# Order of PSUM evacuation between the Scalar and Vector engines in the node product table

A Trainium2 kernel in raw Bass, reviewed for correctness before it was run.

## The reference

~~~python
import numpy as np
import jax
import jax.numpy as jnp
def _softmax(x, axis=-1):
    return jax.nn.softmax(x, axis=axis)
def _gelu(x):
    return jax.nn.gelu(x, approximate=True)
def _silu(x):
    return jax.nn.silu(x)
def _sigmoid(x):
    return jax.nn.sigmoid(x)
def _layernorm(x, axis=-1, eps=1e-05):
    m = jnp.mean(x, axis=axis, keepdims=True)
    v = jnp.var(x, axis=axis, keepdims=True)
    return (x - m) / jnp.sqrt(v + eps)
def _scatter_add(tgt, idx, src, axis=0):
    return tgt.at[idx].add(src)
def _segment_sum(src, seg, n):
    return jax.ops.segment_sum(src, seg, n)
kernel_name = 'mk_gnn_resnorm_d1_gnn_r8_8e77fd'
def setup_inputs(seed: int=0):
    np.random.seed(seed)
    _w = jnp.asarray
    def _rec_inputs():
        import jax
        import jax.numpy as jnp
        _gk = jax.random.key(seed)
        x = -0.000202 + 1 * jax.random.normal(jax.random.fold_in(_gk, 1), (12500, 128), jnp.float32)
        _s = jax.random.randint(jax.random.fold_in(_gk, 2), (200000,), 0, 12500, jnp.int32)
        _d = jax.random.randint(jax.random.fold_in(_gk, 3), (200000,), 0, 12500, jnp.int32)
        _loop = jnp.arange(12500, dtype=jnp.int32)
        src = jnp.concatenate([_s, _d, _loop])
        dst = jnp.concatenate([_d, _s, _loop])
        _o = jnp.argsort(dst, stable=True)
        src = src[_o]
        dst = dst[_o]
        edge_attr_64 = -5.3897e-05 + 0.999841 * jax.random.normal(jax.random.fold_in(_gk, 11), (412500, 64), jnp.float32)
        return (x, src, dst, edge_attr_64)
    x, src, dst, edge_attr_64 = _rec_inputs()
    def _L0_gnn_setup():
        import jax, jax.numpy as jnp
        import numpy as np
        N, E, D, DE, H = (6250, 50000, 128, 64, 8)
        EPS = 1e-05
        SLOPE = 0.2
        key = jax.random.key(seed)
        ks = jax.random.split(key, 16)
        def lin(k, fan_in, fan_out):
            return (jax.random.normal(k, (fan_in, fan_out), jnp.float32) / np.sqrt(fan_in)).astype(jnp.float32)
        return {'node_features': jax.random.normal(ks[0], (N, D), jnp.float32), 'edge_features': jax.random.normal(ks[1], (E, DE), jnp.float32), 'Wn': lin(ks[2], D, D), 'bn': jnp.zeros((D,), jnp.float32), 'Wq': lin(ks[3], D, D), 'bq': jnp.zeros((D,), jnp.float32), 'Wk': lin(ks[4], D, D), 'bk': jnp.zeros((D,), jnp.float32), 'Wv': lin(ks[5], D, D), 'bv': jnp.zeros((D,), jnp.float32), 'We': lin(ks[6], DE, D), 'be': jnp.zeros((D,), jnp.float32), 'A1': lin(ks[7], 3 * D, D), 'b1': jnp.zeros((D,), jnp.float32), 'A2': lin(ks[8], D, H), 'b2': jnp.zeros((H,), jnp.float32), 'gamma': jnp.ones((D,), jnp.float32), 'beta': jnp.zeros((D,), jnp.float32), 'edge_index': jax.random.randint(ks[9], (2, E), 0, N, dtype=jnp.int32)}
    _L0_gnn_all = _L0_gnn_setup()
    _L0_gnn_in = {k: v for k, v in _L0_gnn_all.items() if k in ('Wn', 'bn', 'Wq', 'bq', 'Wk', 'bk', 'Wv', 'bv', 'We', 'be', 'A1', 'b1', 'A2', 'b2', 'gamma', 'beta')}
    del _L0_gnn_all
    return {'x': x, 'src': src, 'dst': dst, 'edge_attr_64': edge_attr_64, 'L0_gnn_Wn': _L0_gnn_in['Wn'], 'L0_gnn_bn': _L0_gnn_in['bn'], 'L0_gnn_Wq': _L0_gnn_in['Wq'], 'L0_gnn_bq': _L0_gnn_in['bq'], 'L0_gnn_Wk': _L0_gnn_in['Wk'], 'L0_gnn_bk': _L0_gnn_in['bk'], 'L0_gnn_Wv': _L0_gnn_in['Wv'], 'L0_gnn_bv': _L0_gnn_in['bv'], 'L0_gnn_We': _L0_gnn_in['We'], 'L0_gnn_be': _L0_gnn_in['be'], 'L0_gnn_A1': _L0_gnn_in['A1'], 'L0_gnn_b1': _L0_gnn_in['b1'], 'L0_gnn_A2': _L0_gnn_in['A2'], 'L0_gnn_b2': _L0_gnn_in['b2'], 'L0_gnn_gamma': _L0_gnn_in['gamma'], 'L0_gnn_beta': _L0_gnn_in['beta']}
def reference(x, src, dst, edge_attr_64, L0_gnn_Wn, L0_gnn_bn, L0_gnn_Wq, L0_gnn_bq, L0_gnn_Wk, L0_gnn_bk, L0_gnn_Wv, L0_gnn_bv, L0_gnn_We, L0_gnn_be, L0_gnn_A1, L0_gnn_b1, L0_gnn_A2, L0_gnn_b2, L0_gnn_gamma, L0_gnn_beta):
    import jax
    import jax.numpy as jnp
    def _L0_gnn_ref(node_features, edge_features, Wn, bn, Wq, bq, Wk, bk, Wv, bv, We, be, A1, b1, A2, b2, gamma, beta, edge_index):
        import jax, jax.numpy as jnp
        import numpy as np
        N, E, D, DE, H = (6250, 50000, 128, 64, 8)
        EPS = 1e-05
        SLOPE = 0.2
        num_nodes = node_features.shape[0]
        h = node_features @ Wn + bn
        q = node_features @ Wq + bq
        k = node_features @ Wk + bk
        v = node_features @ Wv + bv
        eh = edge_features @ We + be
        src, tgt = (edge_index[0], edge_index[1])
        attn_in = jnp.concatenate([q[src], k[tgt], eh], axis=-1)
        hmid = jax.nn.leaky_relu(attn_in @ A1 + b1, SLOPE)
        scores = jax.nn.leaky_relu(hmid @ A2 + b2, SLOPE)
        w = jax.nn.softmax(scores.mean(axis=-1), axis=0)
        out = jax.ops.segment_sum(w[:, None] * v[tgt], src, num_segments=num_nodes)
        y = h + out
        mu = y.mean(axis=-1, keepdims=True)
        var = y.var(axis=-1, keepdims=True)
        return gamma * (y - mu) / jnp.sqrt(var + EPS) + beta
    edge_index = jnp.stack([src, dst])
    x = _layernorm(x + _L0_gnn_ref(x, edge_attr_64, L0_gnn_Wn, L0_gnn_bn, L0_gnn_Wq, L0_gnn_bq, L0_gnn_Wk, L0_gnn_bk, L0_gnn_Wv, L0_gnn_bv, L0_gnn_We, L0_gnn_be, L0_gnn_A1, L0_gnn_b1, L0_gnn_A2, L0_gnn_b2, L0_gnn_gamma, L0_gnn_beta, edge_index), axis=-1)
    return x
_drawn_inputs = setup_inputs
def setup_inputs(seed=0):
    import zlib
    import numpy as np
    out = dict(_drawn_inputs(seed))
    spreads = {'L0_gnn_bn': (0.0, 0.1),
     'L0_gnn_bq': (0.0, 0.8),
     'L0_gnn_bk': (0.0, 0.8),
     'L0_gnn_bv': (0.0, 2.0),
     'L0_gnn_be': (0.0, 0.8),
     'L0_gnn_b1': (0.0, 0.8),
     'L0_gnn_b2': (0.0, 0.8),
     'L0_gnn_gamma': (1.0, 0.2),
     'L0_gnn_beta': (0.0, 0.1)}
    factors = {'edge_attr_64': 55.476,
     'L0_gnn_Wq': 64.0,
     'L0_gnn_Wk': 58.138,
     'L0_gnn_Wv': 64.0,
     'L0_gnn_We': 56.515,
     'L0_gnn_A1': 55.839,
     'L0_gnn_A2': 53.817}
    for name, (base, spread) in spreads.items():
        noise = np.random.default_rng([zlib.crc32(name.encode()), seed]).standard_normal(out[name].shape)
        drawn = base * np.exp(spread * noise) if base else spread * noise
        out[name] = jnp.asarray(drawn.astype(out[name].dtype))
    for name, factor in factors.items():
        out[name] = (out[name] * factor).astype(out[name].dtype)
    return out
~~~

## The kernel before

This version failed with a data race:

~~~text
PsumBankConflict: PSUM bank conflict (core 0): DVE READ(banks) and the earlier Activation READ(banks) both use PSUM bank 0, partitions 0-31, and nothing orders them: the earlier instruction is Activation instruction #14 and engine DVE is only synchronized with Activation instructions through #13. Two engines may not access one 2048-byte PSUM bank within the same 32-partition quadrant at the same time, reads included and whether or not their bytes overlap (here partitions 0-127 on Activation and 0-127 on DVE): the bank is one single-ported RAM per partition and the hardware does not arbitrate. On trn2 the NEFF runs to completion and NRT reports TRAINIUM_NC_ERROR_TYPE_PSUM_COLLISION (NRT_EXEC_COMPLETED_WITH_ERR, code 1004), a colliding read can return corrupted data and a colliding Activation or DVE write is mostly dropped; measured for every pairing of a PE write, an Activation read or write and a DVE read or write in one block, clean across quadrants and across banks. Order the two with a semaphore wait, or put them on different banks. (neuron-cc's scheduler fences such pairs, in a pass concourse does not run; Tile serializes the accesses to each PSUM bank.)
Prior Instruction I-3883 : ACT TensorCopy out=[dt.float32@hidden_set:[[2048, 128], [1, 512]]] in=[dt.float32@banks_set:[[4096, 128], [256, 4], [1, 128]]]  update:S[source_products_copied]++1
[cut]
~~~

Parts that the change does not touch are left out, as marked.

~~~python
from contextlib import ExitStack
import numpy as np
import concourse.bass as bass
from concourse import mybir
F32 = mybir.dt.float32
BF16 = mybir.dt.bfloat16
I32 = mybir.dt.int32
ALU = mybir.AluOpType
ACT = mybir.ActivationFunctionType
AX_X = mybir.AxisListType.X
RED = bass.bass_isa.ReduceOp
P = 128
GROUP = 512
TILES = GROUP // P
PAIR = 2 * GROUP
PT = PAIR // P
CHUNK = 4
WIDE = 3
EXTRA = 1
QUAD = 4
SLOPE = 0.2
EPS = 1e-5
MORE = 256
KEY = 8192.0
OUT_MORE = P
BLOCK_LAG = 3
XA = 3
TURN_PAIRS = 8
LAST_PAIRS = 3
RING = 2 * TURN_PAIRS
SRC_RING = 3
def largest_divisor(n, most):
    return max(d for d in range(1, most + 1) if n % d == 0)
def over_pairs(eng, pairs, blocks, pair_step, node_step):
# ... lines 35 to 54 left out
    for u in range(LAST_PAIRS):
        pair_step(u + TURN_PAIRS * turns, u % 2, u // 2 + halves * turns, u, turns)
def wait(eng, sem, value):
    if not isinstance(value, int) or value > 0:
        eng.wait_ge(sem, value)
def build(nc, x_rows, x_blocks, x_chunks, edges, src_ring, dst_pairs, dst_spans, src_tiles, dst_tiles, wqT, wkT, weT, wv, wn,
          bn, bq, bk, bv, be, A1, b1, A2, b2, gamma, beta, out, n_edges):
    n_pad, D = x_rows.shape
    H = A2.shape[1]
    DE = weT.shape[1]
# ... lines 65 to 69 left out
    CW = CHUNK * P
# ... lines 71 to 78 left out
    pq_dram = nc.dram_tensor("pq_dram", (n_pad, D), F32).ap()
    y_dram = nc.dram_tensor("y_dram", (n_pad + P, D), F32).ap()
    span_dram = nc.dram_tensor("span_dram", (info_parts * info_cols, 2), I32).ap()
    with ExitStack() as ctx:
        def sb(name, shape, dt):
            return ctx.enter_context(nc.sbuf_tensor(name, shape, dt))
        def ps(name, shape, dt):
            return ctx.enter_context(nc.psum_tensor(name, shape, dt))
        def sem(name):
            return ctx.enter_context(nc.semaphore(name))
        pk = sb("pk", [P, blocks + EXTRA, 3, P], BF16)
        xa = sb("xa", [P, XA, CW], F32)
        pk_rest = sb("pk_rest", [P, WIDE, CW], F32)
        w_in = sb("w_in", [P, 2, P], F32)
        we_in = sb("we_in", [P, 2, P], F32)
# ... lines 94 to 152 left out
        zeros_f = sloped[0:1, :, :].rearrange("a h n -> a (h n)")[:, 0:groups]
        pq_sb = hidden[:, 0:WIDE, :].rearrange("p w (j d) -> p w j d", j=CHUNK)
        xt = xa[:, 0:2, :]
        nonzero = rows[:, :, :, :].rearrange("p r k n -> p (r k n)").bitcast(BF16)[:, 0:tiles]
# ... lines 157 to 163 left out
        node_ps = banks[:, 7, :]
        wide = [banks[:, 2 * i:2 * i + 2, :].rearrange("p b (j t d) -> p (b j) t d", j=2, t=2) for i in range(WIDE)]
        fold_ps, bias_ps = banks[:, 6, :], banks[:, 7, 0:1]
        s_weights = sem("weights_loaded")
# ... lines 168 to 196 left out
        s_added = sem("rows_added")
        s_pq = sem("source_products_copied")
        s_pq_out = [sem(f"source_products_stored{i}") for i in range(WIDE)]
        s_edge_used = sem("edges_used")
        s_onehot = sem("onehot_ready")
# ... lines 202 to 250 left out
        EDGE_WEIGHTS, NODE_WEIGHTS = 3 + QUAD, 6
# ... lines 252 to 267 left out
            return info_of(eng, g, 1, blocks // EXTRA + 1), info_of(eng, g, 2, groups * (blocks // EXTRA + 1))
        def row_of(eng, t, b, s):
            eng.dma_start(t[:, :], b.rearrange("(a n) -> a n", a=1).to_broadcast([P, b.shape[0]])).then_inc(s, 16)
        SPAN_STEPS = 2 * info_cols + 5
        halves = (0, tiles // 2), (tiles // 2, tiles)
        MADE = 7
        def pq_stored(eng):
            for n in range(WIDE):
                eng.wait_ge(s_pq_out[n], 16 * ((chunks - n + WIDE - 1) // WIDE))
        block = ctx.enter_context(nc.Block())
        @block.sync
        def _(sp):
            sp.dma_start(w_in[:, 0, :], wqT).then_inc(s_first, 16)
            sp.dma_start(a1_in[:, :, :], A1.rearrange("(c p) n -> p c n", p=P)).then_inc(s_first, 16)
            def src_load(m, slot):
                sp.dma_start(src_i[:, slot, :], src_ring[bass.ds(m, 1), :, :].rearrange("a p n -> (a p) n")).then_inc(
                    s_src[slot], 16)
            src_load(0, 0)
            def products_out(c):
                sp.wait_ge(s_pq, c + 1)
                sp.dma_start(pq_dram[c * CW:(c + 1) * CW, :].rearrange("(j p) d -> p j d", p=P),
                             pq_sb[:, c % WIDE, :, :]).then_inc(s_pq_out[c % WIDE], 16)
            def table_step(c):
                wait(sp, s_table, c - XA + 1)
                sp.dma_start(xa[:, c % XA, :], x_chunks[c, :, :]).then_inc(s_xa[c % XA], 16)
                if c >= XA:
                    products_out(c - XA)
                if c == 1:
                    sp.dma_start(span_in, dst_spans).then_inc(s_span_in, 16)
                if c == info_cols + 4:
                    sp.wait_ge(s_span, SPAN_STEPS)
                    sp.dma_start(span_dram.rearrange("(p g) c -> p (g c)", p=info_parts),
                                 spans[:, 6:8, :].rearrange("p a b -> p (a b)")).then_inc(s_span_out, 16)
                if c == info_cols + 6:
                    sp.wait_ge(s_span_out, 16)
                    sp.dma_start(span_row, span_dram[0:groups, :].rearrange("(a g) c -> a g c", a=1)).then_inc(
                        s_span_row, 16)
            for c in range(chunks):
                table_step(c)
            for c in range(chunks - XA, chunks):
                products_out(c)
            for m in range(1, SRC_RING):
                src_load(m, m)
            sp.dma_start(wv_sb[:, :], wv).then_inc(s_late, 16)
            sp.dma_start(wn_sb[:, :], wn).then_inc(s_late, 16)
            for t, b in ((bv_row, bv), (bn_row, bn), (gamma_row, gamma), (beta_row, beta)):
                row_of(sp, t, b, s_late)
            def pair_step(q, slot, turn):
                wait(sp, s_hidden, 2 * q - 3)
                sp.dma_start(dst_b[:, slot, :],
                             dst_pairs[bass.ds(q, 1), :].to_broadcast([P, PAIR])).then_inc(s_dst[slot], 16)
                wait(sp, s_edge_used, q - 1)
                sp.dma_start(edge[:, slot, :], edges[bass.ds(q, 1), :, :].rearrange("a p n -> (a p) n")).then_inc(
                    s_edge[slot], 16)
            def node_step(i, u):
                if u == 1 and valid(i):
                    wait(sp, s_node_h, i)
                    sp.dma_start(node_x[:, :], x_blocks[bass.ds(i, 1), :, :].rearrange("a p n -> (a p) n")).then_inc(
                        s_node_x, 16)
                if u == 1 and valid(i - 1):
                    wait(sp, s_node_t, 4 * (i - 1))
                    sp.dma_start(node_r[:, :],
                                 x_row_blocks[bass.ds(i - 1, 1), :, :].rearrange("a p n -> (a p) n")).then_inc(
                        s_node_r, 16)
                if u == 0 and valid(i - 2):
                    wait(sp, s_node_y, i - 1)
                    sp.dma_start(y_blocks[bass.ds(i - 2, 1), :, :].rearrange("a p n -> (a p) n"),
                                 node_y[:, :]).then_inc(s_node_y_out, 16)
                if u == 0 and valid(i - 3):
                    wait(sp, s_node_o, i - 2)
                    sp.dma_start(out_blocks[bass.ds(i - 3, 1), :, :].rearrange("a p n -> (a p) n"),
                                 node_o[:, :]).then_inc(s_node_out, 16)
            def turn(i, w, nodes):
                for u in range(TURN_PAIRS):
                    pair_step(u + TURN_PAIRS * i, u % 2, u // 2 + TURN_PAIRS // 2 * i)
                    if nodes:
                        node_step(TURN_PAIRS // 2 * (i - 1) + u // 2, u % 2)
                    if u == 1 and (not isinstance(i, int) or 0 < i < turns - 1):
                        sp.wait_ge(s_added, RING * i)
                        src_load(i + SRC_RING - 1, (w + SRC_RING - 1) % SRC_RING)
            def three_turns(j, nodes):
                for w in range(SRC_RING):
                    turn(SRC_RING * j + w, w, nodes)
            threes = turns // SRC_RING
            halves_of_three = TURN_PAIRS // 2 * SRC_RING
            with_nodes = -(-(blocks + BLOCK_LAG + TURN_PAIRS // 2) // halves_of_three)
            full = (blocks + TURN_PAIRS // 2) // halves_of_three
            for w in range(SRC_RING):
                turn(w, w, w > 0)
            with sp.Fori(1, full) as j:
                three_turns(j, True)
            for j in range(full, with_nodes):
                three_turns(j, True)
            with sp.Fori(with_nodes, threes) as j:
                three_turns(j, False)
            for w in range(turns - SRC_RING * threes):
                turn(SRC_RING * threes + w, w, False)
            for u in range(LAST_PAIRS):
                pair_step(u + TURN_PAIRS * turns, u % 2, u // 2 + TURN_PAIRS // 2 * turns)
            sp.wait_ge(s_left, 1)
            left = sp.value_load(count_i[0:1, 0:1], min_val=1, max_val=tiles)
            with sp.Fori(0, left) as i:
                sp.wait_ge(s_seg_tile, i + 1)
                sp.sem_inc(s_passed, 1)
                t = sp.value_load(tile_i[0:1, 0:1], min_val=0, max_val=tiles - 1)
                with nc.allow_non_contiguous_dma(reason="one index per partition"):
                    sp.dma_start(seg_col[:, 1:2], dst_tiles[bass.ds(t, 1), :].rearrange("a p -> p a")).then_inc(
                        s_seg_dst, 16)
                    sp.dma_start(seg_col[:, 0:1], src_tiles[bass.ds(t, 1), :].rearrange("a p -> p a")).then_inc(
                        s_seg_src, 16)
                sp.dma_start(seg_row[:, :], src_tiles[bass.ds(t, 1), :].to_broadcast([P, P])).then_inc(s_seg_row, 16)
            sp.wait_ge(s_node_out, 16 * blocks)
            sp.wait_ge(s_seg_out, 16 * left)
            sp.sem_inc(s_passed, 1)
        @block.gpsimd
        def _(pool):
            pool.iota(iota_i[:, :], [[P, P]], base=0, channel_multiplier=1).then_inc(s_iota, 1)
            pool.iota(row_i[:, :], [[1, P]], base=0, channel_multiplier=0).then_inc(s_iota, 1)
            pool.memset(ones_f[:, :], 1.0).then_inc(s_const, 1)
            pool.memset(ident[:, :], 0.0).then_inc(s_const, 1)
            pool.memset(ones_b[:, :], 1.0).then_inc(s_const, 1)
            pool.wait_ge(s_const, 3)
            pool.affine_select(out=ident[:, :], in_=ident[:, :], compare_op=ALU.not_equal, fill=1.0, base=0,
                               pattern=[[-1, P]], channel_multiplier=1).then_inc(s_const, 1)
            pool.affine_select(out=before[:, :], in_=ones_f[:, :], compare_op=ALU.is_gt, fill=0.0, base=0,
                               pattern=[[-1, P]], channel_multiplier=1).then_inc(s_const, 1)
            pool.memset(key[:, :], 0.0).then_inc(s_const, 1)
            pool.memset(flag[:, :], 0.0).then_inc(s_const, 1)
            def gather(to, source, at, s):
                pool.indirect_dma_start(to, None, source, bass.IndirectOffsetOnAxis(at, 0)).then_inc(s, 16)
            pool.wait_ge(s_src[0], 16)
            for r in range(RING):
                for k in range(TILES):
                    at = r * TILES + k
                    gather(rows[:, r, k, :], x_rows, src_i[:, 0, at:at + 1], s_rows[r])
            def turn(i, w, later, of=RING):
                pool.wait_ge(s_src[w], 16 * (i // SRC_RING + 1) if isinstance(i, int) else later)
                for r in range(of):
                    pool.wait_ge(s_added, RING * i + r - RING + 1)
                    pool.sem_inc(s_passed, 1)
                    for k in range(TILES):
                        at = r * TILES + k
                        gather(rows[:, r, k, :], pq_dram, src_i[:, w, at:at + 1], s_rows[r])
            pq_stored(pool)
            for w in range(1, SRC_RING):
                turn(w, w, None)
            threes = turns // SRC_RING
            with pool.Fori(1, threes) as j:
                for w in range(SRC_RING):
                    turn(SRC_RING * j + w, w, 16 * j + 16)
            for i in range(SRC_RING * threes, turns):
                turn(i, i % SRC_RING, None)
            turn(turns, turns % SRC_RING, None, 2 * LAST_PAIRS)
            pool.wait_ge(s_soft, 2)
            pool.partition_all_reduce(cols[:, 1:2], cols[:, 0:1], P, RED.max).then_inc(s_max, 1)
            pool.wait_ge(s_counts, 4)
            pool.partition_all_reduce(cols[:, 7:8], cols[:, 6:7], P, RED.add).then_inc(s_counts, 1)
            pool.wait_ge(s_left, 1)
            pool.wait_ge(s_y_init, 16)
            pool.wait_ge(s_node_y_out, 16 * blocks)
            pool.wait_ge(s_node_out, 16 * blocks)
            left = pool.value_load(count_i[0:1, 0:1], min_val=1, max_val=tiles)
            with pool.Fori(0, left) as i:
                pool.wait_ge(s_seg_key, 2 * i + 3)
                pool.sem_inc(s_passed, 1)
                pool.partition_all_reduce(cols[:, 9:10], cols[:, 8:9], P, RED.max).then_inc(s_seg_max, 1)
                pool.wait_ge(s_seg_dst, 16 * i + 16)
                pool.sem_inc(s_passed, 1)
                pool.indirect_dma_start(seg_x[:, :], None, x_rows,
                                        bass.IndirectOffsetOnAxis(seg_col[:, 1:2], 0)).then_inc(s_seg_x, 16)
                pool.wait_ge(s_seg_src, 16 * i + 16)
                pool.sem_inc(s_passed, 1)
                pool.indirect_dma_start(seg_y[:, :], None, y_dram,
                                        bass.IndirectOffsetOnAxis(seg_col[:, 0:1], 0)).then_inc(s_seg_y, 16)
                pool.indirect_dma_start(seg_xs[:, :], None, x_rows,
                                        bass.IndirectOffsetOnAxis(seg_col[:, 0:1], 0)).then_inc(s_seg_xs, 16)
                pool.wait_ge(s_seg, 10 * i + 10)
                pool.sem_inc(s_passed, 1)
                pool.indirect_dma_start(y_dram, bass.IndirectOffsetOnAxis(seg_to[:, 0:1], 0), seg_y[:, :],
                                        None).then_inc(s_seg_y_out, 16)
                pool.wait_ge(s_seg_ln, 11 * i + 11)
                pool.sem_inc(s_passed, 1)
                pool.indirect_dma_start(out, bass.IndirectOffsetOnAxis(seg_to[:, 0:1], 0), seg_o[:, :],
                                        None).then_inc(s_seg_out, 16)
                pool.wait_ge(s_seg_y_out, 16 * i + 16)
                pool.wait_ge(s_seg_out, 16 * i + 16)
        @block.scalar
        def _(act):
            act.dma_start(w_in[:, 1, :], wkT).then_inc(s_first, 16)
            for n, b in enumerate((bq, bk, be, b1)):
                act.dma_start(bcols[:, n:n + 1], b.rearrange("(p a) -> p a", a=1)).then_inc(s_bias, 16)
            act.dma_start(we_in[:, 0, 0:DE], weT).then_inc(s_weights, 16)
            act.dma_start(we_in[:, 1, DE:P], weT).then_inc(s_weights, 16)
            act.dma_start(a2_sb[:, :], A2).then_inc(s_weights, 16)
            act.wait_ge(s_b2_zero, 1)
            for j in range(QUAD):
                act.dma_start(b2_cols[32 * j:32 * j + H, 0:1], b2.rearrange("(p a) -> p a", a=1)).then_inc(
                    s_weights, 16)
            def middle(c):
                act.wait_ge(s_pk_rest, c + 1)
                act.copy(pk[:, c * CHUNK:(c + 1) * CHUNK, 1, :],
                         pk_rest[:, c % WIDE, :].rearrange("p (j d) -> p j d", j=CHUNK)).then_inc(s_pk_mid, 1)
            def table_step(c):
                act.wait_ge(s_table, c + 1)
                act.copy(pk[:, c * CHUNK:(c + 1) * CHUNK, 0, :], wide[c % WIDE][:, :, 1, :]).then_inc(s_pk_hi, 1)
                wait(act, s_pq_out[c % WIDE], 16 * (c // WIDE))
                act.copy(pq_sb[:, c % WIDE, :, :], wide[c % WIDE][:, :, 0, :]).then_inc(s_pq, 1)
                if c > 0:
                    middle(c - 1)
            for c in range(chunks):
                table_step(c)
            middle(chunks - 1)
            act.wait_ge(s_bias_col, 1)
            act.wait_ge(s_late, 16 * NODE_WEIGHTS)
            act.dma_start(y_dram[n_pad:n_pad + P, :], bn_row[:, :]).then_inc(s_y_init, 16)
            def heads_slope(quad, slot):
                act.wait_ge(s_heads, QUAD * quad + QUAD if not isinstance(quad, int) else
                            min(QUAD * quad + QUAD, groups))
                wait(act, s_head_l, quad)
                act.activation(head_s[:, :], heads[slot], ACT.Identity, bias=b2_cols[:, 1:2],
                               scale=SLOPE).then_inc(s_head_s, 1)
            def pair_step(q, slot, turn, u, i):
                for h in range(2):
                    g = 2 * q + h
                    if isinstance(g, int) and g < RING:
                        act.wait_ge(s_turned_x, g + 1)
                        wait(act, s_added, g - 1)
                        act.copy(xt[:, h, :], node_ps).then_inc(s_xt, 1)
                    act.wait_ge(s_added, g + 1)
                    wait(act, s_hidden, g - 1)
                    act.activation(sloped[:, h, :], pre[2 * slot + h], ACT.Identity, bias=bias_col[:, 1:2],
                                   scale=SLOPE).then_inc(s_sloped, 1)
                if slot == 0 and (not isinstance(q, int) or q > 0):
                    heads_slope(quad_of(q, u, i) - 1, quad_slot(q, u, 1))
            def node_step(i, u):
                n, b = (1, i - 1) if u == 0 else (0, i)
                if valid(b):
                    act.wait_ge(s_node_m[n], b + 1)
                    act.activation(node_m[:, n, 2:3], node_m[:, n, 1:2], ACT.Sqrt, bias=cols[:, 12:13]).then_inc(
                        s_node_sd[n], 1)
            over_pairs(act, pairs, blocks, pair_step, node_step)
            heads_slope(quads - 1, (quads - 1) % 2)
            act.wait_ge(s_soft, 3)
            for n, (a, b) in enumerate(halves):
                act.activation(score[:, a:b], score[:, a:b], ACT.Exp, bias=cols[:, 2:3], scale=1.0 / H,
                               accum_out=cols[:, 13 + n:14 + n]).then_inc(s_exp, 1)
            act.wait_ge(s_left, 1)
            left = act.value_load(count_i[0:1, 0:1], min_val=1, max_val=tiles)
            with act.Fori(0, left) as i:
                for n in range(2):
                    act.wait_ge(s_seg_ln, 11 * i + (2, 9)[n])
                    act.activation(seg_m[:, n, 2:3], seg_m[:, n, 1:2], ACT.Sqrt, bias=cols[:, 12:13]).then_inc(
                        s_seg_sd, 1)
        @block.tensor
        def _(pe):
            fold = fold_ps.rearrange("p (c n) -> p c n", c=4)
            pe.wait_ge(s_first, 48)
            for n in range(2):
                last = pe.matmul(fold[:, n, :], w_in[:, n, :], a1_in[:, n, :], start=True, stop=True)
            last.then_inc(s_fold, 1)
            def table_step(c):
                pe.wait_ge(s_xa[c % XA], 16 * (c // XA + 1))
                if c == 0:
                    pe.wait_ge(s_folded, 1)
                wait(pe, s_pk_rest, c - WIDE + 1)
                wait(pe, s_pq, c - WIDE + 1)
                for j in range(CHUNK):
                    last = pe.matmul(wide[c % WIDE][:, j, :, :].rearrange("p t d -> p (t d)"),
                                     xa[:, c % XA, j * P:(j + 1) * P],
                                     w_fold[:, 0:2, :].rearrange("p t d -> p (t d)"), start=True, stop=True)
                last.then_inc(s_table, 1)
                if c == info_cols:
                    pe.wait_ge(s_bias, 64)
                    for n in range(3):
                        pe.matmul(bias_ps, a1_in[:, n, :], bcols[:, n:n + 1], start=(n == 0), stop=(n == 2))
                    pe.wait_ge(s_weights, 16 * EDGE_WEIGHTS)
                    pe.wait_ge(s_cast, 2)
                    pe.matmul(fold[:, 2, :], we_in[:, 0, :], a1_in[:, 2, :], start=True, stop=True)
                    pe.matmul(fold[:, 3, :], we_in[:, 1, :], a1_in[:, 2, :], start=True, stop=True).then_inc(s_fold, 1)
            for c in range(chunks):
                table_step(c)
            pe.wait_ge(s_pk_lo, chunks)
            pe.wait_ge(s_pk_mid, chunks)
            pe.wait_ge(s_pk_hi, chunks)
            pe.wait_ge(s_const, MADE)
            pe.wait_ge(s_pq, chunks)
            pe.wait_ge(s_wide_a2, 2 + QUAD)
            pe.wait_ge(s_folded, 3)
            pe.wait_ge(s_info, 8)
            pe.sem_inc(s_extra_used, 1)
            flat = pk[:, :, :, :].rearrange("p b c n -> p (b c n)")
            def score_mm(g, j, quad, slot, last=False):
                pe.wait_ge(s_hidden, g + 1)
                if j == 0:
                    wait(pe, s_head_l, quad - 1)
                pe.matmul(heads[slot], a2_wide[:, j, :], hidden[:, j, :], start=(j == 0), stop=(j == QUAD - 1 or last),
                          skip_group_check=True).then_inc(s_heads, 1)
            def heads_turn(quad):
                pe.wait_ge(s_head_l, quad + 1)
                wait(pe, s_score, quad)
                for k in range(TILES):
                    last = pe.transpose(turned[:, k * P:(k + 1) * P], head_l[:, k * P:(k + 1) * P], ident[:, :])
                last.then_inc(s_head_t, 1)
            def add_rows(q, h, slot, u, i):
                pe.wait_ge(s_rows[2 * u + h], 64 * (i + 1))
                for k in range(TILES):
                    last = pe.matmul(pre[2 * slot + h][:, k * P:(k + 1) * P], rows[:, 2 * u + h, k, :], ident[:, :],
                                     is_transpose=True, start=False, stop=(k == TILES - 1), skip_group_check=True)
                last.then_inc(s_added, 1)
            def turn_early(g):
                pe.wait_ge(s_rows[g], 64)
                wait(pe, s_xt, g)
                for k in range(TILES):
                    last = pe.transpose(node_ps[:, k * P:(k + 1) * P], rows[:, g, k, :], ident[:, :])
                last.then_inc(s_turned_x, 1)
            def add_early(g, h, slot):
                pe.wait_ge(s_xt, g + 1)
                pe.matmul(pre[2 * slot + h], w_fold[:, 0, :], xt[:, h, :], start=False, stop=True,
                          skip_group_check=True).then_inc(s_added, 1)
            def pair_step(q, slot, turn, u, i):
                for h in range(2):
                    g = 2 * q + h
                    to = pre[2 * slot + h]
                    early = isinstance(g, int) and g < RING
                    if early:
                        turn_early(g)
                    if h == 0:
                        pe.wait_ge(s_edge[slot], 16 * (turn + 1))
                    wait(pe, s_hidden, g - QUAD + 1)
                    product = pe.matmul(to, w_fold[:, 2 + h, :], edge[:, slot, :], start=True, stop=False,
                                        skip_group_check=True)
                    if h == 1:
                        product.then_inc(s_edge_used, 1)
                    else:
                        word = word_of(pe, g)
                    first, more = window_of(word, h)
                    pe.wait_ge(s_onehot, g + 1)
                    for c in range(3):
                        last = pe.matmul(to, flat[:, bass.ds(first * (3 * P) + c * P, P)], onehot[:, h, :],
                                         start=False, stop=False, skip_group_check=True)
                    last.then_inc(s_onehot_used, 1)
                    with pe.If(more > 0):
                        n_extra, n_before = rounds_of(pe, g)
                        with pe.Fori(0, n_extra) as r:
                            pe.wait_ge(s_extra, n_before + r + 1)
                            done = (first + r * EXTRA).with_bounds(min_val=0, max_val=blocks - 1)
                            for w in range(EXTRA):
                                for c in range(3):
                                    at = done * (3 * P) + (1 + w) * 3 * P + c * P
                                    last = pe.matmul(to, flat[:, bass.ds(at, P)], extra[:, w, :],
                                                     start=False, stop=False, skip_group_check=True)
                            last.then_inc(s_extra_used, 1)
                    if early:
                        add_early(g, h, slot)
                    else:
                        add_rows(q, h, slot, u, i)
                    if h == 1:
                        score_mm(2 * q, 2 * slot, quad_of(q, u, i), quad_slot(q, u, 0))
                        if slot == 1 and (not isinstance(q, int) or q > 1):
                            heads_turn(quad_of(q, u, i) - 1)
                    elif not isinstance(q, int) or q > 0:
                        back = 1 - slot
                        score_mm(2 * q - 1, 2 * (1 - slot) + 1, quad_of(q, u, i) - back, quad_slot(q, u, back))
            def node_step(i, u):
                if u == 0 and valid(i):
                    if isinstance(i, int) and i == 0:
                        pe.wait_ge(s_late, 16 * NODE_WEIGHTS)
                    pe.wait_ge(s_node_x, 16 * (i + 1))
                    wait(pe, s_node_y, i)
                    pe.matmul(node_ps[:, 0:P], node_x[:, :], wn_sb[:, :], start=True, stop=True).then_inc(s_node_h, 1)
            over_pairs(pe, pairs, blocks, pair_step, node_step)
            score_mm(groups - 1, (groups - 1) % QUAD, quads - 1, (quads - 1) % 2, True)
            heads_turn(quads - 2)
            heads_turn(quads - 1)
            pe.wait_ge(s_exp, 2)
            pe.matmul(pre[0][:, 0:1], ones_f[:, :], cols[:, 13:14], start=True, stop=False)
            pe.matmul(pre[0][:, 0:1], ones_f[:, :], cols[:, 14:15], start=False, stop=True).then_inc(s_total, 1)
            pe.wait_ge(s_soft, 5)
            for c in range(key_cols):
                last = pe.matmul(pre[1][0:key_parts, c:c + 1], nonzero[:, c * key_parts:(c + 1) * key_parts],
                                 ones_b[:, :], start=True, stop=True)
            last.then_inc(s_counts, 1)
            pe.wait_ge(s_left, 1)
            left = pe.value_load(count_i[0:1, 0:1], min_val=1, max_val=tiles)
            with pe.Fori(0, left) as i:
                pe.wait_ge(s_seg_x, 16 * i + 16)
                pe.wait_ge(s_seg, 10 * i + 3)
                pe.matmul(pre[0][:, 0:P], seg_x[:, :], seg_w[:, :], start=True, stop=True).then_inc(s_seg_mm, 1)
                pe.wait_ge(s_seg, 10 * i + 4)
                pe.matmul(pre[0][:, P:2 * P], seg_t[:, :], wv_sb[:, :], start=True, stop=False)
                pe.matmul(pre[0][:, P:2 * P], seg_w[:, :], bv_row[:, :], start=False, stop=True).then_inc(s_seg_mm, 1)
        @block.vector
        def _(dve):
            dve.memset(b2_cols[:, :], 0.0).then_inc(s_b2_zero, 1)
            dve.memset(a2_wide[:, :, :], 0.0).then_inc(s_wide_a2, 1)
            dve.memset(we_in[:, 0, DE:P], 0.0).then_inc(s_cast, 1)
            dve.memset(we_in[:, 1, 0:DE], 0.0).then_inc(s_cast, 1)
            dve.wait_ge(s_iota, 2)
            dve.tensor_copy(iota_f[:, :], iota_i[:, :]).then_inc(s_cast, 1)
            dve.memset(cols[:, 12:13], EPS).then_inc(s_cast, 1)
            dve.memset(zeros_f, 0.0).then_inc(s_zeros, 1)
            dve.wait_ge(s_fold, 1)
            fold = fold_ps.rearrange("p (c n) -> p c n", c=4)
            dve.tensor_copy(w_fold[:, 0:2, :], fold[:, 0:2, :]).then_inc(s_folded, 1)
            sv = span_in.rearrange("p (g n) -> p g n", g=info_cols)
            def low(c):
                dve.wait_ge(s_pk_mid, c + 1)
                dve.tensor_tensor(pk[:, c * CHUNK:(c + 1) * CHUNK, 2, :],
                                  pk_rest[:, c % WIDE, :].rearrange("p (j d) -> p j d", j=CHUNK),
                                  pk[:, c * CHUNK:(c + 1) * CHUNK, 1, :], ALU.subtract).then_inc(s_pk_lo, 1)
            def table_step(c):
                dve.wait_ge(s_pk_hi, c + 1)
                dve.tensor_tensor(pk_rest[:, c % WIDE, :].rearrange("p (j d) -> p j d", j=CHUNK),
                                  wide[c % WIDE][:, :, 1, :],
                                  pk[:, c * CHUNK:(c + 1) * CHUNK, 0, :], ALU.subtract).then_inc(s_pk_rest, 1)
                if c > 0:
# ... lines 684 to 740 left out
            INFO_STEPS = rounds, rounds_before, words, double_words
# ... lines 742 to 754 left out
            def windows(q, slot, turn, h, word, part):
# ... lines 756 to 758 left out
                    if h == 0:
                        dve.wait_ge(s_dst[slot], 16 * (turn + 1))
                    wait(dve, s_onehot_used, g - 1)
                    dve.tensor_scalar(onehot[:, h, :], dst, iota_f[:, bass.ds(first, 1)], None,
                                      ALU.is_equal).then_inc(s_onehot, 1)
# ... lines 764 to 773 left out
            def relu(g, h, j):
                dve.wait_ge(s_sloped, g + 1)
                wait(dve, s_heads, g - QUAD + 1)
                dve.scalar_tensor_tensor(out=hidden[:, j, :], in0=pre[j], scalar=bias_col[:, 0:1],
                                         in1=sloped[:, h, :], op0=ALU.add, op1=ALU.max).then_inc(s_hidden, 1)
            def heads_relu(quad, slot):
                dve.wait_ge(s_head_s, quad + 1)
                wait(dve, s_head_t, quad)
                dve.scalar_tensor_tensor(out=head_l[:, :], in0=heads[slot], scalar=b2_cols[:, 0:1], in1=head_s[:, :],
                                         op0=ALU.add, op1=ALU.max).then_inc(s_head_l, 1)
# ... lines 784 to 810 left out
            def node_step(i, u):
                if u == 0 and valid(i - 1):
                    b = i - 1
                    inverse(0, b)
                    wait(dve, s_node_o, b)
                    dve.tensor_scalar(node_t[:, :], node_y[:, :], node_m[:, 0, 0:1], node_m[:, 0, 3:4], ALU.subtract,
                                      ALU.mult).then_inc(s_node_t, 1)
# ... lines 818 to 825 left out
                if u == 1 and valid(i - 1):
                    b = i - 1
                    inverse(1, b)
                    wait(dve, s_node_out, 16 * b)
                    dve.tensor_scalar(node_o[:, :], node_t[:, :], node_m[:, 1, 0:1], node_m[:, 1, 3:4], ALU.subtract,
                                      ALU.mult).then_inc(s_node_o, 1)
                if u == 1 and valid(i):
                    if isinstance(i, int) and i == 0:
                        dve.wait_ge(s_late, 16 * NODE_WEIGHTS)
                    dve.wait_ge(s_node_h, i + 1)
                    wait(dve, s_node_y_out, 16 * i)
                    dve.tensor_tensor(node_y[:, :], node_ps[:, 0:P], bn_row[:, :], ALU.add).then_inc(s_node_y, 1)
                    moments(0, i, node_y, lambda: dve.wait_ge(s_node_y, i + 1))
# ... lines 839 to 942 left out
_ROWS = ("x_rows", "x_blocks", "x_chunks", "edges", "src_ring", "dst_pairs", "dst_spans", "src_tiles", "dst_tiles", "wqT", "wkT",
# ... lines 944 to 972 left out
def kernel(**inputs):
# ... lines 974 to 978 left out
    args = [nc.dram_tensor(k, a.shape, mybir.dt.from_np(a.dtype), kind="ExternalInput").ap() for k, a in arrays.items()]
    rows = arrays["in_x_rows_dram"].shape[0] + OUT_MORE
    out = nc.dram_tensor("out_0_dram", (rows, d), F32, kind="ExternalOutput").ap()
# ... lines 982 to 985 left out
~~~

## The change

The table phase multiplies each 512-node chunk by both folded weight matrices and leaves the two products side by side in a pair of PSUM banks. ScalarE and VectorE evacuate them: the destination product is split into three bf16 parts for one-hot matmuls, and the source product goes to DRAM as fp32 for later gathers. The change moves ScalarE's copy of the source product from `table_step(c)` into `middle(c)`, behind the wait for VectorE's remainder. The three reads of a chunk's banks then run one after another, while ScalarE starts the next chunk's high part in between.

~~~diff
--- before.py
+++ after.py
@@ -464,15 +464,15 @@
                 act.dma_start(b2_cols[32 * j:32 * j + H, 0:1], b2.rearrange("(p a) -> p a", a=1)).then_inc(
                     s_weights, 16)
             def middle(c):
                 act.wait_ge(s_pk_rest, c + 1)
+                wait(act, s_pq_out[c % WIDE], 16 * (c // WIDE))
+                act.copy(pq_sb[:, c % WIDE, :, :], wide[c % WIDE][:, :, 0, :]).then_inc(s_pq, 1)
                 act.copy(pk[:, c * CHUNK:(c + 1) * CHUNK, 1, :],
                          pk_rest[:, c % WIDE, :].rearrange("p (j d) -> p j d", j=CHUNK)).then_inc(s_pk_mid, 1)
             def table_step(c):
                 act.wait_ge(s_table, c + 1)
                 act.copy(pk[:, c * CHUNK:(c + 1) * CHUNK, 0, :], wide[c % WIDE][:, :, 1, :]).then_inc(s_pk_hi, 1)
-                wait(act, s_pq_out[c % WIDE], 16 * (c // WIDE))
-                act.copy(pq_sb[:, c % WIDE, :, :], wide[c % WIDE][:, :, 0, :]).then_inc(s_pq, 1)
                 if c > 0:
                     middle(c - 1)
             for c in range(chunks):
                 table_step(c)
~~~

## The check

The check is the build for the chip, then a run in the instruction-level simulator with its race detector on. The run must end, and the outputs must be finite and agree with the reference within bounds. The ways it can end:

A. it passes
B. a data race: two accesses to the same memory (SBUF, PSUM or DRAM) that nothing orders, a PSUM bank conflict among them
C. a semaphore race: a wait that different increments can meet, or an increment or clear that is not ordered with a wait and can change what the wait sees
D. deadlock or hang: instructions wait on each other for ever, whether the build finds the cycle, the simulator stops, or the run times out
E. NaN or inf turns up in an output or on the way
F. wrong values: finite, but they differ from the reference by more than the check allows
G. a read of memory that was never written or still holds another tile's data, or an access out of bounds
H. the build refuses the kernel: no space, an operand or instruction that the hardware rules do not allow, or a check of the builder such as low-precision accumulation
I. the chip stops the program with an error

## The review, before the run

**PSUM banks 0-5 (`wide`), the highest risk.** Chunk c uses banks 2(c%3) and 2(c%3)+1. The PSUM page of the Trainium skill says that two engines on one bank and quadrant collide even when both only read, so every pair must be ordered.
- PE write to ScalarE high copy: `act.wait_ge(s_table, c + 1)`.
- High copy to VectorE remainder: `dve.wait_ge(s_pk_hi, c + 1)`.
- Remainder to ScalarE source copy: the moved copy now follows `act.wait_ge(s_pk_rest, c + 1)`. In the old order it was Activation instruction #14, directly after the high copy (#13) that released VectorE. That is the reported pair, and it is now ordered.
- Source copy to the PE write of chunk c+3: PE waits for `s_pk_rest` and `s_pq` at (c+3)-3+1 = c+1. This covers all three readers, the high copy transitively.
- ScalarE's high copy of c+1 may overlap VectorE's remainder of c. Neighbouring chunks never share a bank with `WIDE = 3`.

**Hand-over to the main phase.** `pre` and `heads` appear to reuse these banks. PE first waits for `s_pk_lo`, `s_pk_mid`, `s_pk_hi` and `s_pq` at `chunks`. The final `middle(chunks - 1)` supplies the last `s_pq`, so increments still number `chunks`.

**`pq_sb`.** The wait `s_pq_out[c % WIDE] >= 16 * (c // WIDE)` moved together with the copy. Slot c%3 has been stored exactly c//3 times before chunk c, and only one store per slot is in flight. SP stores after `s_pq >= c + 1`. The Pool gather waits for every store through `pq_stored`.

**Deadlock.** `s_pq` for chunk c now comes in ScalarE's step c+1.
- SP at step c wants `s_pq >= c-2`, which is `middle(c-3)` inside ScalarE step c-2. That needs PE chunk c-2, whose `xa` load SP issued two steps earlier, and VectorE's remainder c-3.
- `middle(c)` waits for the store of c-3, issued in SP step c. The last one, for chunk `chunks-1`, needs the store of `chunks-4`, issued in SP step `chunks-1`.
- PE chunk c needs `s_pq >= c-2`, which depends on PE chunk c-2 at the latest. There is no cycle.
- At `c == info_cols + 4` SP blocks on `s_span` after issuing `xa` for that chunk and the store of `info_cols + 1`. VectorE can still finish step `info_cols + 4`, including `low`, as before the change.
- VectorE's wait for `span_row` is not shown. It would deadlock only if it stood before the remainder of chunk `info_cols + 3`, three steps ahead of SP's load.

**`pk_rest`.** VectorE overwrites slot c%3 at c+3, after `low(c)` has waited for `s_pk_mid >= c+1`.

**Main loop, unchanged.** `pre` runs PE, `s_added`, ScalarE, `s_sloped`, VectorE, `s_hidden`, PE at g-4. `heads` runs through `s_heads`, `s_head_s` and `s_head_l`. Bank 7 is passed by `s_turned_x` and `s_xt` for the first 16 groups, then by `s_node_h` and `s_node_y`. All are chained. The last two `heads_turn` calls and the final short quad match 806 groups.

**Values and build.** The copy has the same operands, shapes and dtypes, so the arithmetic is unchanged. The earlier version already built and reached simulation. With weights scaled by about 55 the softmax is nearly one-hot, and fp32 rounding is far below the expected gap between top scores.

**Least trust.** `pq_sb` aliases `hidden[:, 0:WIDE, :]`. The first 16 groups use rows gathered before `pq_stored(pool)`, so that wait does not protect VectorE's first `relu` writes from SP stores still reading `hidden`. A wait of VectorE's own for the stores would protect them. `pq_stored(eng)` takes an engine, which suggests such a call in the omitted VectorE lines, but it cannot be confirmed. The old run stopped at chunk 0, so nothing later is proven by that run.

A 0.74, B 0.12, C 0.02, D 0.04, E 0.01, F 0.04, G 0.02, H 0.005, I 0.005.
Forecast: A.

## The result

The version failed with a data race.

~~~text
RaceCondition: Single-core race (core 0)
WRITE(pk_rest) without proper synchronization with prior op READ(pk_rest) which is DVE instruction #13, but this WRITE is only synchronized with DVE instructions through #12.
Prior Instruction I-14691 : DVE TensorTensor wait:S[pk_mid_made]>=1 out=[dt.bfloat16@pk_set+256:[[38784, 128], [384, 4], [1, 128]]] in=[dt.float32@pk_rest_set:[[1536, 128], [1, 512]], dt.bfloat16@pk_set+128:[[38784, 128], [384, 4], [1, 128]]] op=AluOpType.subtract  update:S[pk_low_made]++1
Current Instruction I-14701 : DVE TensorTensor wait:S[pk_high_made]>=4 out=[dt.float32@pk_rest_set:[[1536, 128], [1, 512]]] in=[dt.float32@banks_set+128:[[4096, 128], [256, 4], [1, 128]], dt.bfloat16@pk_set+4608:[[38784, 128], [384, 4], [1, 128]]] op=AluOpType.subtract  update:S[pk_rest_made]++1
~~~

## The repair

A later version passed the same check. Against the failing version:

~~~diff
--- before.py
+++ after.py
@@ -671,18 +671,19 @@
             dve.tensor_copy(w_fold[:, 0:2, :], fold[:, 0:2, :]).then_inc(s_folded, 1)
             sv = span_in.rearrange("p (g n) -> p g n", g=info_cols)
             def low(c):
                 dve.wait_ge(s_pk_mid, c + 1)
                 dve.tensor_tensor(pk[:, c * CHUNK:(c + 1) * CHUNK, 2, :],
                                   pk_rest[:, c % WIDE, :].rearrange("p (j d) -> p j d", j=CHUNK),
                                   pk[:, c * CHUNK:(c + 1) * CHUNK, 1, :], ALU.subtract).then_inc(s_pk_lo, 1)
             def table_step(c):
                 dve.wait_ge(s_pk_hi, c + 1)
+                wait(dve, s_pk_lo, c - WIDE + 1)
                 dve.tensor_tensor(pk_rest[:, c % WIDE, :].rearrange("p (j d) -> p j d", j=CHUNK),
                                   wide[c % WIDE][:, :, 1, :],
                                   pk[:, c * CHUNK:(c + 1) * CHUNK, 0, :], ALU.subtract).then_inc(s_pk_rest, 1)
                 if c > 0:
                     low(c - 1)
                 if c < info_cols:
                     if c == 0:
                         dve.wait_ge(s_span_in, 16)
                     for n, op in enumerate((ALU.min, ALU.max)):
~~~

## Why

**The two accesses.** The message names both loop trips through its offsets.
- The prior read waits for `pk_mid_made>=1`, writes `pk_set+256` (block 0, third part) and reads `pk_rest` from its first slot. That is `low(0)`.
- The write waits for `pk_high_made>=4` and reads `pk_set+4608`. Since 4608 = 12 * 3 * 128, this is block 12, the first block of chunk 3. It is the remainder in `table_step(3)`, and 3 % `WIDE` = 0, so it overwrites the slot that `low(0)` read.

Both run on VectorE. The checker did not take VectorE's program order as ordering here. It wants a wait that follows from the earlier instruction's completion.

**Why the write falls one short.** VectorE's order in the table phase is remainder 0, remainder 1, `low(0)`, remainder 2, `low(1)`, remainder 3, with span instructions in between. The message puts `low(0)` at #13.

Eight VectorE instructions stand before the table. Remainder 0 is then #9. If the partly cut min/max loop issues two instructions at chunk 0, those are #10 and #11, remainder 1 is #12 and `low(0)` is #13. This fits the message.

Remainder 3 waits only on `dve.wait_ge(s_pk_hi, c + 1)`. ScalarE's order is high 0, high 1, `middle(0)`, high 2, `middle(1)`, high 3. The latest VectorE work that ScalarE has waited for before high 3 is in `middle(1)`: `act.wait_ge(s_pk_rest, c + 1)`, that is `s_pk_rest >= 2`, remainder 1. `middle(2)`, which waits for remainder 2 and so would cover `low(0)`, comes after high 3.

The path through PE gives less. Its matmuls for chunk 3 wait for `s_pk_rest >= 1` and `s_pq >= 1`, hence remainder 0. The wait in `low(1)` on `s_pk_mid >= 2` leads back to `middle(1)` and remainder 1 as well. Everything known at the write ends at #12, one instruction before the read.

By the printed waits, the remainder of chunk c is ordered only behind remainder c-2, while `low(c-3)` is issued after remainder c-2.

**Where it came from.** By reading, the change did not create this gap. In the earlier order `middle(1)` also preceded high 3 and waited for the same count, and the source copy adds no wait on VectorE. The earlier run stopped at chunk 0's bank conflict, before any slot of `pk_rest` was reused, so it could not show this. The earlier order with only the new wait was not run. The moved copy did remove the reported bank conflict: this run went past chunk 0, and the later version still has the move.

**The repair.** The single added line `wait(dve, s_pk_lo, c - WIDE + 1)` removes the fault. At c = 3 it waits for `s_pk_lo >= 1`, which `low(0)`, the first to increment it, supplies; at c it waits for `low(c-3)`. For c below 3 the value is not positive and `wait` does nothing. It cannot block for ever, since `low(c-3)` precedes it in VectorE's own order.

The wait states the real dependency, so it orders the slot's reuse rather than hiding it from the check. The rest of the hunk is context. The later version passed.

## On a chip

Harm on a chip is not shown: the stale data that the VectorE page of the Trainium skill measures between two Vector instructions comes from a read after a write with no semaphore between, and the page says one intervening Vector instruction removes it. Here the order is a write after a read, and at least remainder 2 and `low(1)` stand between the two, on a queue the skill describes as strictly first in, first out. Nothing shown measures this case, so the checker's objection is all that is established.

## The review in hindsight

The fault was passed over in one line: "VectorE overwrites slot c%3 at c+3, after `low(c)` has waited for `s_pk_mid >= c+1`." That wait proves that ScalarE's `middle(c)` has finished reading the slot. It says nothing about the completion of `low(c)`, which reads the slot too. Program order on VectorE was taken as enough, unchecked.

The printed code gave two signs. `low` ends in `.then_inc(s_pk_lo, 1)`, yet the only wait on that semaphore printed before the review is PE's, at `chunks`. And the node phase guards the same pattern on the same engine: VectorE runs `wait(dve, s_node_o, b)`, its own semaphore, before it rewrites `node_t`. The remainder had no such line.

The bank analysis was right: the moved copy ordered the reported pair. The remark that the old run proved nothing past chunk 0 was also right, but it was not turned into a recheck of each ring's own-engine readers. The place given least trust, `pq_sb` over `hidden`, needed no change in the passing version.

## What to carry to other kernels

When a buffer ring is reused, list every reader of a slot, including readers on the engine that writes it next, and find a wait that implies each reader's completion, or, for a compute reader on the writing engine, an explicit drain. VectorE's in-order queue did not satisfy this race detector: it asked for a semaphore value that implies that the earlier instruction has finished. When one race is repaired, trace the buffers of the same loop through their first wrap, because the earlier run may have stopped before reaching it.
